# A change to a kernel

A Trainium2 kernel in raw Bass. Each change is traced through the code before it is run; then its result is given, and at the end why.

## The inputs

From the reference program:

~~~python
kernel_name = 'mk_seq_postln_d2_jaxref_r8_3cc907'
~~~

The reference program's inputs, by name, type and shape:

~~~text
L0_attn_x: float32 [4, 512, 128]
L0_attn_w_qkv: float32 [128, 384]
L0_attn_wo: float32 [128, 128]
L0_attn_lambda_q1: float32 [8]
L0_attn_lambda_q2: float32 [8]
L0_attn_lambda_k1: float32 [8]
L0_attn_lambda_k2: float32 [8]
L0_attn_norm_w: float32 [16, 8]
L0_ffn_w_gate: float32 [352, 128]
L0_ffn_w_up: float32 [352, 128]
L0_ffn_w_down: float32 [128, 352]
L1_attn_Wq: float32 [128, 1024]
L1_attn_bq: float32 [1024]
L1_attn_Wk: float32 [128, 256]
L1_attn_bk: float32 [256]
L1_attn_Wv: float32 [128, 256]
L1_attn_bv: float32 [256]
L1_attn_Wo: float32 [1024, 128]
L1_attn_bo: float32 [128]
L1_ffn_Wr: float32 [128, 8]
L1_ffn_br: float32 [8]
L1_ffn_ln_g: float32 [128]
L1_ffn_ln_b: float32 [128]
L1_ffn_W1: float32 [8, 128, 512]
L1_ffn_b1: float32 [8, 512]
L1_ffn_W2: float32 [8, 512, 128]
L1_ffn_b2: float32 [8, 128]
~~~

## The kernel

This version passes the check below. Parts that the changes do not touch are left out, as marked.

~~~python
from contextlib import ExitStack
import concourse.bass as bass
from concourse import mybir
ALU = mybir.AluOpType
ACT = mybir.ActivationFunctionType
AX = mybir.AxisListType.X
F32 = mybir.dt.float32
BF16 = mybir.dt.bfloat16
U32 = mybir.dt.uint32
P = 128
BATCH, T, E = 4, 512, 128
NT = T // P
H0, HD0 = 16, 8
NG = 8
HF = 4
NTERM = 6
Q_PART = (0, 0, 1, 1, 0, 2)
K_PART = (0, 1, 0, 1, 2, 0)
M_ROW = NTERM * 4
# ... lines 20 to 25 left out
PW = 1280
TSTEP, TW = 3 * P, 15 * P
NE, FF1 = 8, 512
LN_EPS = 1e-5
NEG = -1e30
EXPONENT = 0x7F800000
A_LEAD = 13
STEPS = [(s, c) for s in range(-4, 19) for c in range(4)]
def steps(r):
    return STEPS if r < 1 else [(s, c) for s, c in STEPS if s >= -1]
# ... lines 36 to 38 left out
def max_rows_at(s, c):
    return ((s + 1) // 2,) if c == 1 and s % 2 == 1 and -1 <= s <= 13 else ()
MAX_SLOT, ROW_SLOT = {}, {}
# ... lines 42 to 45 left out
        ROW_SLOT[_g] = len(MAX_SLOT) + len(ROW_SLOT)
SLOTS = len(MAX_SLOT) + len(ROW_SLOT)
# ... lines 48 to 55 left out
AV_PARTS = {}
for _m in range(16):
    for _u, _at in enumerate(((_m + 1, 1), (_m + 1, 2), (_m + 1, 3), (_m + 2, 0) if _m % 2 == 0 else (_m + 1, 3))):
# ... lines 59 to 71 stand in the diff
SUM_SCALED = {6: 0, 7: 1, 9: 2, 10: 3}
TURN_LAG, OUT_LAG = 3, 7
V_FIRST, V_END = 5, NV + 4
# ... lines 75 to 83 left out
def banks0(r):
    return {-1: ((0, 1, 5), (2, 3, 6)), 0: ((0, 1, 6), (2, 3, 5))}.get(r, ((0, 1), (2, 3)))
def build(nc, x, w_qkv, wo, lq1, lq2, lk1, lk2, norm_w, w_gate, w_up, w_down,
# ... lines 87 to 92 stand in the diff
            return ctx.enter_context(nc.sbuf_tensor(name, shape, dt))
        def sem(name):
            return ctx.enter_context(nc.semaphore(name))
        cst = sb("cst", [P, P + HF + 1 + NE])
        ident = cst[:, 0:P]
# ... lines 98 to 113 left out
        wo1_sb = sb("wo1_sb", [P, 8, E])
        bqk = sb("bqk", [P, 2, 12])
        bv_sb = sb("bv_sb", [P, NKV * D1])
        bo_sb = sb("bo_sb", [P, E])
# ... lines 118 to 127 stand in the diff
        XP = sb("XP", [P, NT, E])
        ZB = sb("ZB", [P, NT, E])
        ZC = sb("ZC", [P, NT, E])
        xT = sb("xT", [P, T])
        xnT = sb("xnT", [P, T])
# ... lines 133 to 135 left out
        bnB, mvB, stB = sb("bnB", [P, NT, 6]), sb("mvB", [P, NT, 2]), sb("stB", [P, 2, NT])
        bnC, mvC, stC = sb("bnC", [P, NT, 6]), sb("mvC", [P, NT, 2]), sb("stC", [P, 2, NT])
        PROB = sb("PROB", [P, 2 * 4 * PW])
# ... lines 139 to 144 stand in the diff
        masks_in = PROB[:, 7712:8480].rearrange("p (a m n) -> p a m n", a=2, m=3)
        lam_in = PROB[:, 7680:7712].rearrange("p (a n) -> p a n", a=4)
        QREG = sb("QREG", [P, 8 * T])
# ... lines 148 to 150 left out
        hT = QREG[:, 2816:3584].rearrange("p (s c n) -> p s c n", s=2, c=3)
        q_sc = sb("q_sc", [P, 2, 88])
# ... lines 153 to 163 stand in the diff
        rem = RREG[:, 3 * T:5 * T].rearrange("p (c n) -> p c n", c=2)
        qst = sb("qst", [P, NG, T], BF16)
        kst = sb("kst", [P, NG, T], BF16)
# ... lines 167 to 170 left out
        mrow0 = sb("mrow0", [48, P], BF16)
# ... lines 172 to 182 left out
        rt = sb("rt", [P, 5, NT, NE])
        rs1 = sb("rs1", [P, 4, NT])
        ps = ctx.enter_context(nc.psum_tensor("ps", [P, 8, 512], F32))
        first_in, ffn_in, qk_in, weights_in = sem("first_in"), sem("ffn_in"), sem("qk_in"), sem("weights_in")
        setup_act, setup_pe, setup_dve, setup_pool = sem("setup_act"), sem("setup_pe"), sem("setup_dve"), sem("setup_pool")
        act_order, dve_order, pool_order = sem("act_order"), sem("dve_order"), sem("pool_order")
        x_in, xr_in = sem("x_in"), sem("xr_in")
        xn_turned, xnT_ready, proj0 = sem("xn_turned"), sem("xnT_ready"), sem("proj0")
        hi_ready, rem_ready, parts_ready = sem("hi_ready"), sem("rem_ready"), sem("parts_ready")
        parts_out, terms_in, v0_ready = sem("parts_out"), sem("terms_in"), sem("v0_ready")
        slot0_full, slot0_free = sem("slot0_full"), sem("slot0_free")
        parts0_ready, max0_in = sem("parts0_ready"), sem("max0_in")
        s0_ready, exp0_done, av0_done = sem("s0_ready"), sem("exp0_done"), sem("av0_done")
        o0_out, o0_turned, o0_kept = sem("o0_out"), sem("o0_turned"), sem("o0_kept")
        ms_ready, rms_ready, on_ready, y0_ready, att0_sum = (sem("ms_ready"), sem("rms_ready"), sem("on_ready"),
                                                             sem("y0_ready"), sem("att0_sum"))
        varB, stdB, lnB = sem("varB"), sem("stdB"), sem("lnB")
        varC, stdC, lnC = sem("varC"), sem("stdC"), sem("lnC")
        xs_ready, xq_ready, x_turned, xT_ready = sem("xs_ready"), sem("xq_ready"), sem("x_turned"), sem("xT_ready")
        gu_ready, silu_done, hid_done = sem("gu_ready"), sem("silu_done"), sem("hid_done")
        hs_ready, hq_ready, hid_turned, hT_ready = sem("hs_ready"), sem("hq_ready"), sem("hid_turned"), sem("hT_ready")
        down0, ffn_sum = sem("down0"), sem("ffn_sum")
        proj1, v1_ready, rope_ready, qk_ready = sem("proj1"), sem("v1_ready"), sem("rope_ready"), sem("qk_ready")
        a1_ready, max1_done, exp1_done, rcp1_ready = sem("a1_ready"), sem("max1_done"), sem("exp1_done"), sem("rcp1_ready")
        scaled1, scaled1_dve = sem("scaled1"), sem("scaled1_dve")
        turned1, kept1_dve, kept1_act = sem("turned1"), sem("kept1_dve"), sem("kept1_act")
# ... lines 209 to 217 stand in the diff
        def bcast(row, n):
# ... lines 219 to 225 stand in the diff
            for i, w in enumerate((w_gate, w_up)):
                ffn_loads.append((w_in[:, 384 * i:384 * i + 256].rearrange("p (c n) -> p c n", c=2),
                                  w[0:256, :].rearrange("(c p) n -> p c n", p=P)))
                ffn_loads.append((w_in[0:96, 384 * i + 256:384 * i + 384], w[256:FF0, :]))
            for i, v in enumerate((lq1, lk1, lq2, lk2)):
                ffn_loads.append((lam_in[:, i], bcast(v, HD0)))
            ffn_loads.append((nw_sb[:, :], bcast(norm_w, P)))
            qk_loads = [(wq_sb[:, 0], Wq), (wk_in[:, :], Wk)]
            loads = [
                (wo0_sb[:, :], wo), (rope_sb[:, :, :], rope),
                (wv_sb[:, :], Wv), (wo1_sb[:, :, :], Wo.rearrange("(c p) n -> p c n", p=P)),
# ... lines 237 to 248 stand in the diff
            for h in range(2):
                qk_loads.append((bqk[64 * h:64 * h + 64, 0, 8:12], bk_rows))
                for u in range(2):
                    to, of_ = 64 * h + 32 * u, 64 * h + 32 * (1 - u)
                    qk_loads.append((bqk[to:to + 32, 1, 0:8], bq_rows[of_:of_ + 32, :]))
                    qk_loads.append((bqk[to:to + 32, 1, 8:12], bk_rows[32 * (1 - u):32 * (1 - u) + 32, :]))
            def fetch(k):
                if k:
                    sp.wait_ge(xn_turned, k)
                sp.dma_start(ZC[:, :, :], x_rows[k]).then_inc(x_in, 16)
            def fetch_again(k):
                if k:
                    sp.wait_ge(att0_sum, k)
                sp.dma_start(XN[:, :, :], x_rows[k]).then_inc(xr_in, 16)
            def store_parts(k):
                if k:
                    sp.wait_ge(terms_in, 16 * 2 * HF * k)
                for c, part in enumerate((Q_PART, K_PART)):
                    sp.wait_ge(parts_ready, 2 * k + c + 1)
                    for t in range(NTERM):
                        dst = terms_dram[c, t].rearrange("d j g n -> (j g) d n")
                        sp.dma_start(dst, split[:, c, part[t]]).then_inc(parts_out, 16)
                sp.wait_ge(parts_out, 16 * 2 * NTERM * (k + 1))
            def load_terms(k):
                if k:
                    sp.wait_ge(av0_done, 32 * k)
                for c, dst in ((1, kst), (0, qst)):
# ... lines 276 to 287 stand in the diff
            for dst, src in ((cst[:, 0:P], const[:, 0:P]), (cst[:, P:], const[:, 3 * P:]), (wqkv_sb[:, :], w_qkv)):
                sp.dma_start(dst, src).then_inc(first_in, 16)
            fetch(0)
            sp.wait_ge(setup_pool, 2)
            for dst, src in ffn_loads:
                sp.dma_start(dst, src, allow_slow_non_contiguous=True).then_inc(ffn_in, 16)
            for dst, src in qk_loads:
                sp.dma_start(dst, src, allow_slow_non_contiguous=True).then_inc(qk_in, 16)
            n_loads[:] = [len(ffn_loads), len(qk_loads), len(loads)]
            store_parts(0)
            load_terms(0)
            fetch_again(0)
# ... lines 300 to 307 stand in the diff
                    fetch(r + 2)
                    store_parts(r + 2)
                    load_terms(r + 2)
                    fetch_again(r + 2)
            sp.wait_ge(row_out, 16 * BATCH)
        @block.gpsimd
        def _(pool):
            for i in range(2):
                pool.memset(w_in[96:128, 384 * i + 256:384 * i + 384], 0.0).then_inc(setup_pool, 1)
            pool.wait_ge(setup_pool, 2)
            pool.memset(v0[:, :, :, :], 0.0).then_inc(setup_pool, 1)
            pool.memset(kst[:, :, :], 1.0).then_inc(setup_pool, 1)
            pool.memset(eps[:, 0:1], LN_EPS).then_inc(setup_pool, 1)
# ... lines 321 to 327 stand in the diff
                own[0] += 1
            def settle():
                pool.wait_ge(pool_order, own[0])
# ... lines 331 to 340 left out
            def max_parts0(k, g):
                pool.wait_ge(slot0_free, SLOTS * k + MAX_SLOT[16 * g + 15] + 1)
                if g >= 2:
                    pool.wait_ge(slot0_full, SLOTS * k + ROW_SLOT[g - 2] + 1)
                if NG * k + g:
                    pool.wait_ge(parts0_ready, NG * k + g)
                three([mparts0[:, g % 2, 16 * i:16 * i + 16] for i in range(3)], mx0[:, g % 2], mrem0[:, :], parts0_ready)
            def scale_probs(r, v):
                pool.wait_ge(rcp1_ready, NV * r + v + 1)
                w = P * (v % 4 + 1)
                for half in range(1 if v % 4 == 3 else 2):
                    tile = prob1[:, half, P * (v % 4) * (v % 4 + 1) // 2:][:, 0:w]
                    pool.tensor_scalar(tile, tile, rsum1[:, 2 * v + half:2 * v + half + 1], None, ALU.mult).then_inc(scaled1, 1)
            def rope_sum(r, i):
# ... lines 355 to 357 left out
                pool.tensor_tensor(dst, ropeT[:, i % 2, 0], ropeT[:, i % 2, 1], ALU.add).then_inc(qk_ready, 1)
            def quantise(a, c, n, done):
# ... lines 360 to 365 left out
                step(pool.tensor_tensor(a, a, c, ALU.add))
                yield
                settle()
                step(pool.tensor_tensor(a, a, c, ALU.subtract))
                yield
# ... lines 371 to 378 stand in the diff
                for g in range(NG):
                    if k < BATCH:
                        max_parts0(k, g)
                    if hidden and g in (2, 3):
                        if g == 2:
# ... lines 384 to 389 stand in the diff
                        pool.wait_ge(xs_ready, k + 1)
                    next(rounds)
                if nx < BATCH and v in (10, 13):
                    split_next(nx, (v - 10) // 3)
            def attention1(r):
# ... lines 395 to 403 left out
                for v in range(len(SUM_SCALED), V_END):
                    if v < NV:
                        scale_probs(r, v)
                    if v == 10:
                        bow = bo_sb[:, :].rearrange("p (a n) -> p a n", a=1).broadcast_to([P, NT, E])
                        pool.tensor_tensor(X[:, :, :], X[:, :, :], bow, ALU.add).then_inc(bo_added, 1)
# ... lines 410 to 413 left out
            pool.wait_ge(weights_in, 16 * n_loads[2])
# ... lines 415 to 418 left out
        def _(dve):
            own = [0]
            def step(ins):
                ins.then_inc(dve_order, 1)
                own[0] += 1
            def settle():
                dve.wait_ge(dve_order, own[0])
# ... lines 426 to 432 left out
            def setup(ins):
                ins.then_inc(setup_dve, 1)
                n_setup[0] += 1
            def settle_setup():
                dve.wait_ge(setup_dve, n_setup[0])
            def scales(src, a, c, n, step, settle, done=None):
# ... lines 439 to 444 left out
                step(dve.tensor_scalar(r, r, 1.0 - 2.0 ** -24, None, ALU.mult)); settle()
                step(dve.tensor_tensor(blk(a), blk(src), r.rearrange("p (b a) -> p b a", a=1).broadcast_to([P, nb, QB]), ALU.mult)); settle()
                last = dve.tensor_scalar(c.bitcast(U32), a.bitcast(U32), EXPONENT, None, ALU.bitwise_and)
                if done is None:
                    step(last)
# ... lines 450 to 456 stand in the diff
            values_of_next(0, 6)
# ... lines 458 to 463 stand in the diff
            setup(dve.tensor_reduce(lam_s[:, 0:2], lam_w[:, :, :], AX, ALU.add))
            settle_setup()
            lam_at = n_setup[0]
            dve.wait_ge(setup_act, 1)
            setup(dve.scalar_tensor_tensor(lam[:, :], lam_s[:, 2:3], LAMBDA_INIT, lam_s[:, 3:4], ALU.add, ALU.subtract))
# ... lines 469 to 476 left out
            dve.wait_ge(qk_in, 16 * n_loads[1])
# ... lines 478 to 492 left out
            each = lambda t: t.rearrange("p (t a) -> p t a", a=1).broadcast_to([P, NT, NE])
            every = lambda t: t.rearrange("p (a n) -> p a n", a=1).broadcast_to([P, NT, NE])
            tiles = lambda bank: ps[:, bank, :].rearrange("p (t n) -> p t n", t=NT)
# ... lines 496 to 504 left out
            def scale(src, dst, mv, st, std, n, done):
                dve.wait_ge(std, n)
                step(dve.reciprocal(st[:, 1], st[:, 0])); settle()
                for t in range(NT):
                    ins = dve.tensor_scalar(dst[:, t], src[:, t], mv[:, t, 0:1], st[:, 1, t:t + 1], ALU.subtract, ALU.mult)
                    if t < NT - 1:
# ... lines 511 to 517 stand in the diff
                step(dve.tensor_reduce(q_sc[:, 0, at:at + n // QB], blocks(src), AX, ALU.max, apply_absolute_value=True))
            def block_scale(n):
                s, r = q_sc[:, 0, 0:n // QB], q_sc[:, 1, 0:n // QB]
# ... lines 521 to 523 left out
                step(dve.tensor_scalar(r, r, 1.0 - 2.0 ** -24, None, ALU.mult))
            def over_scale(src, a, n, at=0):
                r = q_sc[:, 1, at:at + n // QB].rearrange("p (b a) -> p b a", a=1).broadcast_to([P, n // QB, QB])
# ... lines 527 to 532 stand in the diff
                    dve.wait_ge(xn_turned, min(i + 3, BATCH))
                    dve.wait_ge(bo_added, i + 1)
                    dve.tensor_tensor(ZC[:, :, :], X[:, :, :], tiles(5), ALU.add).then_inc(att1_sum, 1)
                    dve.wait_ge(att1_sum, i + 1)
                    centre(ZC, bnC, mvC, varC)
                if (s, c) == (-1, 3):
                    if i:
                        dve.wait_ge(row_out, 16 * i)
                    scale(ZC, XP, mvC, stC, stdC, 3 * i + 1, lnC)
                if (s, c) == (0, 2):
                    dve.wait_ge(xc_turned, 2 * i + 1)
                    dve.tensor_copy(xTC[:, :], ps[:, 5, :]).then_inc(xTC_ready, 1)
                    centre(XP, bnC, mvC, varC)
                if (s, c) == (1, 0):
                    dve.wait_ge(logits_ready, i + 1)
                    step(dve.tensor_tensor(L, ps[:, 5, 0:NT * NE].rearrange("p (t n) -> p t n", t=NT), every(br_sb[:, :]), ALU.add)); settle()
                    step(dve.tensor_reduce(top, L, AX, ALU.max)); settle()
                    step(dve.tensor_tensor(IS, L, each(top), ALU.is_equal))
# ... lines 551 to 588 stand in the diff
                    scale(ZC, XP, mvC, stC, stdC, 3 * i + 3, lnC)
            def gated(r, t, bank):
                dve.wait_ge(silu_done, NT * r + t + 1)
                dve.tensor_tensor(hid[:, t], hid[:, t], ps[:, bank + 1, 0:FF0], ALU.mult).then_inc(hid_done, 1)
            def ffn_stream(s, c, r):
# ... lines 594 to 613 left out
                if (s, c) in DOWN_KEEP:
                    t = DOWN_KEEP[s, c]
                    dve.wait_ge(down0, NT * r + t + 1)
                    dve.tensor_tensor(ZB[:, t], XA[:, t], ps[:, 7, 384:512], ALU.add).then_inc(ffn_sum, 1)
# ... lines 618 to 622 left out
            def maxima0(s, c, k):
                max_banks = banks0(k - 1)[1]
                for n in maxima_at(s, c):
                    ga, j, qt = n // 16, n % 4, n % 16 // 4
                    col = 4 * j + qt
                    dve.wait_ge(slot0_full, SLOTS * k + MAX_SLOT[n] + 1)
                    if n % 16 == 0 and NG * k + ga >= 2:
                        dve.wait_ge(parts0_ready, NG * k + ga - 1)
                    dve.tensor_reduce(mx0[:, ga % 2, col:col + 1], ps[:, max_banks[MAX_SLOT[n] % len(max_banks)], :], AX, ALU.max,
                                      negate=True).then_inc(slot0_free, 1)
# ... lines 633 to 637 left out
            def overlap(r):
                k, i = r + 1, r - 1
                for s, c in steps(r):
                    if k < BATCH:
                        maxima0(s, c, k)
                    if 0 <= r < BATCH:
                        ffn_stream(s, c, r)
                    if 0 <= i < BATCH:
                        experts_stream(s, c, i)
                    if k < BATCH and (s, c) in O0_TURN:
                        g = O0_TURN[s, c]
                        dve.wait_ge(o0_turned, NG * k + g + 1)
                        src = ps[:, 7, :].rearrange("p (q j r) -> p q j r", q=NT, j=HF)[:, :, :, 0:HD0 + 1]
                        dve.tensor_copy(oall_g[:, NT * g:NT * g + NT], src).then_inc(o0_kept, 1)
# ... lines 652 to 685 left out
            def input0(k, v):
# ... lines 687 to 703 left out
                rows = lambda t: t.rearrange("p t n -> p (t n)")
# ... lines 705 to 794 left out
            dve.wait_ge(weights_in, 16 * n_loads[2])
# ... lines 796 to 799 left out
        def _(act):
            def turn_next(k, bank=7):
                act.wait_ge(xn_turned, k + 1)
                act.copy(xnT[:, :], ps[:, bank, :]).then_inc(xnT_ready, 1)
# ... lines 804 to 810 left out
            def std_b(n):
                act.wait_ge(varB, n)
                act.activation(stB[:, 0], mvB[:, :, 1], ACT.Sqrt, bias=eps[:, 0:1]).then_inc(stdB, 1)
            def std_c(n):
                act.wait_ge(varC, n)
                act.activation(stC[:, 0], mvC[:, :, 1], ACT.Sqrt, bias=eps[:, 0:1]).then_inc(stdC, 1)
            EX, OG = rt[:, 1], rt[:, 4]
            def experts_stream(s, c, i):
                if (s, c) == (-1, 1):
                    std_c(3 * i + 1)
                if (s, c) == (0, 3):
                    std_c(3 * i + 2)
# ... lines 823 to 833 stand in the diff
                act.wait_ge(gu_ready, NT * r + t + 1)
                act.activation(hid[:, t], ps[:, bank, 0:FF0], ACT.Silu).then_inc(silu_done, 1)
# ... lines 836 to 850 left out
            def overlap(r):
                k, i = r + 1, r - 1
                s0_banks = banks0(r)[0]
                for s, c in steps(r):
                    if k < BATCH:
                        if 0 <= s < 16:
                            if c in (0, 2) and s >= 2:
                                act.wait_ge(av0_done, 32 * k + 2 * (s - 2) + 1 + c // 2)
                            if c == 0 and s == 0 and k >= 2:
                                act.wait_ge(av1_done, 8 * (k - 1))
                            for q in (8 * s + 2 * c, 8 * s + 2 * c + 1):
                                act.wait_ge(s0_ready, 128 * k + q + 1)
                                act.activation(prob0[:, s % 2, q % 4, q % 8 // 4], ps[:, s0_banks[q % len(s0_banks)], :], ACT.Exp,
                                               scale=float(HD0) ** -0.5).then_inc(exp0_done, 1)
                        if (s, c) in O0_OUT:
                            g = O0_OUT[s, c]
                            act.wait_ge(av0_done, 32 * k + 4 * (g + 1))
                            if g >= 4:
                                act.wait_ge(o0_turned, NG * k + g - 3)
                            elif k:
                                act.wait_ge(y0_ready, k)
                            act.copy(osb[:, g % 4], ps[:, 4, :]).then_inc(o0_out, 1)
                    if 0 <= r < BATCH:
                        ffn_stream(s, c, r)
                    if 0 <= i < BATCH:
                        experts_stream(s, c, i)
# ... lines 877 to 941 left out
            act.wait_ge(weights_in, 16 * n_loads[2])
# ... lines 943 to 946 left out
        def _(pe):
            half = lambda i: slice(64 * i, 64 * i + 64)
            def turn_next(k, bank=7):
                pe.wait_ge(x_in, 16 * (k + 1))
                if k:
                    pe.wait_ge(o0_kept, NG * k)
# ... lines 953 to 955 left out
            def project_next(k, c, bank=7):
# ... lines 957 to 960 left out
                pe.matmul(ps[:, bank, :], wqkv_sb[:, c * E:(c + 1) * E], xnT[:, :], start=True, stop=True).then_inc(proj0, 1)
# ... lines 962 to 966 left out
            def transpose_tiles(src, bank, done):
                for t in range(NT):
                    ins = pe.transpose(ps[:, bank, P * t:P * (t + 1)], src[:, t, :], ident)
                ins.then_inc(done, 1)
            def experts_stream(s, c, i):
                if (s, c) == (0, 1):
                    pe.wait_ge(lnC, 3 * i + 1)
                    transpose_tiles(XP, 5, xc_turned)
                if (s, c) == (0, 3):
                    pe.wait_ge(xTC_ready, i + 1)
# ... lines 977 to 1013 stand in the diff
                else:
                    pe.wait_ge(hid_done, NT * r + t)
# ... lines 1016 to 1039 left out
            def scores0(s, c, k):
                max_banks = banks0(k - 1)[1]
                nm = len(max_banks)
                for n in maxima_at(s, c):
                    j, qt, at = n % 4, n % 16 // 4, MAX_SLOT[n]
                    rows = slice(32 * j, 32 * j + M_ROW)
# ... lines 1046 to 1049 left out
                    if at >= nm:
                        pe.wait_ge(slot0_free, SLOTS * k + at - nm + 1)
                    pe.matmul(ps[:, max_banks[at % nm], :], qst[rows, n // 16, P * qt:P * (qt + 1)], kst[rows, n // 16, :],
                              start=True, stop=True).then_inc(slot0_full, 1)
                for g in max_rows_at(s, c):
                    at = ROW_SLOT[g]
                    pe.wait_ge(parts0_ready, NG * k + g + 1)
                    pe.wait_ge(slot0_free, SLOTS * k + at - nm + 1)
                    pe.transpose(ps[:, max_banks[at % nm], :].bitcast(BF16)[0:48, 0:P], mparts0[:, g % 2], identb).then_inc(slot0_full, 1)
            def overlap(r):
# ... lines 1060 to 1062 left out
                for s, c in steps(r):
                    if k < BATCH:
                        if 0 <= s < 16:
# ... lines 1066 to 1068 left out
                            for q in (8 * s + 2 * c, 8 * s + 2 * c + 1):
                                j, kt = q % 4, 2 * (s % 2) + q % 8 // 4
                                rows = slice(32 * j, 32 * j + M_ROW + 3)
# ... lines 1072 to 1245 left out
def shape_constants(np):
    p = np.arange(P)
    const = np.zeros((P, 3 * P + HF + 1 + NE), np.float32)
# ... lines 1249 to 1258 left out
def kernel(**inputs):
# ... lines 1260 to 1265 left out
    const, rope = shape_constants(_np)
    given = [(name, _np.ascontiguousarray(inputs[name])) for name in _INS] + [("const", const), ("rope", rope)]
    for name, a in given:
        arrays[f"in_{name}_dram"] = a
        args.append(nc.dram_tensor(f"in_{name}_dram", a.shape, _mybir.dt.from_np(a.dtype), kind="ExternalInput").ap())
    args.append(nc.dram_tensor("out_0_dram", (BATCH, T, E), F32, kind="ExternalOutput").ap())
# ... lines 1272 to 1274 left out
~~~

## The check

Each version is built for the chip and then run in the instruction-level simulator with its race detector on. The run must end, and the outputs must be finite and agree with the reference within bounds. A version can fail by a data race, a semaphore race, a deadlock, NaN or inf, wrong values, a read of memory that it has not written, or a refusal by the build. The simulator fills memory that was never written with NaN and refuses most reads of bytes that still belong to an earlier tile.

## Change 1, to the kernel above

~~~diff
--- before.py
+++ after.py
@@ -59,13 +59,21 @@
         AV_PARTS.setdefault(_at, []).append((_m, _u))
 O0_TURN = {(10, 2): 0, (11, 2): 1, (12, 0): 2, (12, 2): 3, (13, 0): 4, (14, 0): 5, (15, 3): 6, (17, 3): 7}
 O0_OUT = {(2 * g + 3, 0): g for g in range(NG)}
-UP, OUT, COMBINE = {}, {}, {}
-for _n in range(8 * NE):
-    _at = 11 + 57 * _n // (8 * NE)
-    _table = (UP, OUT)[_n % 8 // 4]
-    _table.setdefault((_at // 4, _at % 4), []).append((_n // 8, _n % 4))
-    if _n % 8 == 7:
-        COMBINE[(_at + 1) // 4, (_at + 1) % 4] = _n // 8
+NBLK = (T + NE * (P - 1)) // P
+WROW = 2 * FF1 + FF1 // P
+WBUFS = 4
+N_POOL_SETUP = 9 + 4 + NBLK + 2 * NE - 1
+GROUPS = [range(g, min(g + 4, NBLK)) for g in range(0, NBLK, 4)]
+def at_step(x):
+    return x // 4, x % 4
+def weights_uses(i, j):
+    b = j % WBUFS
+    return i * len(range(b, NBLK, WBUFS)) + j // WBUFS + 1
+UP = {at_step(25 + 3 * j): j for j in range(NBLK)}
+OUT = {at_step(27 + 3 * j): j for j in range(NBLK)}
+Y_KEEP = {at_step(28 + 3 * g[-1]): n for n, g in enumerate(GROUPS)}
+XS_TURN = {(5, 0): 0, (5, 2): 1, (6, 0): 2}
+XS_KEEP = {(5, 1): 0, (5, 3): 1, (6, 1): 2}
 QK_ORDER = (8, 0, 1, 9, 2, 3, 10, 4, 5, 11, 6, 7)
 NV = 32
 QK_SCORES = {4: 0, 5: 1, 7: 2, 8: 3, 10: 4}
@@ -87,6 +95,9 @@
           Wq, bq, Wk, bk, Wv, bv, Wo, bo, Wr, br, ln_g, ln_b, W1, b1, W2, b2, const, rope, out):
     x_rows = x.rearrange("b (t p) e -> b p t e", p=P)
     out_rows = out.rearrange("b (t p) e -> b p t e", p=P)
+    xs_dram = nc.dram_tensor("xs_sorted", (NBLK * P, E), F32, kind="Internal").ap()
+    ys_dram = nc.dram_tensor("ys_sorted", (NBLK * P, E), F32, kind="Internal").ap()
+    wpack_dram = nc.dram_tensor("expert_w", (NE, P, WROW), F32, kind="Internal").ap()
     terms_dram = nc.dram_tensor("qk_terms", (2, NTERM, 4, HF, NG, T), BF16, kind="Internal").ap()
     with ExitStack() as ctx:
         def sb(name, shape, dt=F32):
@@ -118,10 +129,32 @@
         wr_sb = sb("wr_sb", [P, NE])
         br_sb = sb("br_sb", [P, NE])
         lng = sb("lng", [P, 2])
-        w1_sb = sb("w1_sb", [P, NE, FF1])
-        w2_sb = sb("w2_sb", [P, NE, FF1 // P, E])
-        b1_sb = sb("b1_sb", [P, NE, FF1 // P])
-        b2_sb = sb("b2_sb", [NE, E])
+        tri, ones = sb("tri", [P, P], BF16), sb("ones", [P, P], BF16)
+        one = sb("one", [1, P])
+        tab = sb("tab", [P, 4 + NBLK + NE * NE])
+        full, at_block = tab[:, 0:4], tab[:, 4:4 + NBLK]
+        below = tab[:, 4 + NBLK:].rearrange("p (e f) -> p e f", e=NE)
+        EXREG = sb("EXREG", [P, NE * WROW])
+        w_all = EXREG[:, :].rearrange("p (e n) -> p e n", e=NE)
+        wbuf = EXREG[:, 0:WBUFS * WROW].rearrange("p (b n) -> p b n", b=WBUFS)
+        ex = [WBUFS * WROW]
+        def part_of_ex(n):
+            ex[0] += n
+            return EXREG[:, ex[0] - n:ex[0]]
+        xs = part_of_ex(NBLK * P).rearrange("p (j n) -> p j n", j=NBLK)
+        ys = xs
+        xsT = part_of_ex(NBLK * P)
+        b2buf = part_of_ex(WBUFS * P)
+        over = part_of_ex(4 * NE).rearrange("p (e k) -> p e k", e=NE)
+        nblk, first, last = part_of_ex(NE), part_of_ex(NE), part_of_ex(NE)
+        lower = part_of_ex(NE * NE).rearrange("p (e f) -> p e f", e=NE)
+        ended = part_of_ex(NBLK * NE).rearrange("p (j e) -> p j e", e=NE)
+        ebf = part_of_ex(NBLK)
+        slot = part_of_ex(NT * NE).rearrange("p (t e) -> p t e", t=NT)
+        posf = part_of_ex(NT)
+        ohb = sb("ohb", [P, NT, NE], BF16)
+        pos = sb("pos", [P, NT], U32)
+        eb = sb("eb", [1, NBLK], mybir.dt.int32)
         XN = sb("XN", [P, NT, E])
         XA = sb("XA", [P, NT, E])
         X = sb("X", [P, NT, E])
@@ -139,6 +172,7 @@
         prob0 = PROB[:, 0:2 * HF * 2 * T].rearrange("p (s j k n) -> p s j k n", s=2, j=HF, k=2)
         prob1 = PROB[:, 0:2 * PW].rearrange("p (h n) -> p h n", h=2)
         probT = PROB[:, 2 * PW:2 * PW + 4 * TW].rearrange("p (s h n) -> p s h n", s=2, h=2)
+        tri_in = PROB[:, 8480:8480 + P]
         w_in = PROB[:, 0:1120]
         w_qn = PROB[:, 1120:2240]
         wk_in = PROB[:, 7168:7424]
@@ -153,11 +187,10 @@
         MREG = sb("MREG", [P, 6 * T])
         k1 = MREG[:, 0:4 * T].rearrange("p (g n) -> p g n", g=NKV)
         v1 = MREG[:, 4 * T:6 * T].rearrange("p (t n) -> p t n", t=NT)
-        hE = MREG[:, 0:4 * T].rearrange("p (f n) -> p f n", f=4)
+        hE = MREG[:, 0:2 * T].rearrange("p (s f n) -> p s f n", s=2, f=4)
         hid = MREG[:, 0:1408].rearrange("p (t n) -> p t n", t=NT)
         hl = MREG[:, 0:1408]
-        acc = MREG[:, 4 * T:5 * T].rearrange("p (t n) -> p t n", t=NT)
-        ohT = MREG[0:NE, 5 * T:6 * T]
+        yg = MREG[:, 2 * T:3 * T].rearrange("p (t n) -> p t n", t=NT)
         RREG = sb("RREG", [P, 5 * T])
         ropeT = RREG[:, 0:4 * T].rearrange("p (s u n) -> p s u n", s=2, u=2)
         split = RREG[:, 0:3 * T].bitcast(BF16).rearrange("p (c s n) -> p c s n", c=2, s=3)
@@ -209,9 +242,14 @@
         av1_done, oT_ready = sem("av1_done"), sem("oT_ready")
         y1_ready, att1_sum, bo_added = sem("y1_ready"), sem("att1_sum"), sem("bo_added")
         xc_turned, xTC_ready, logits_ready, lc_ready = sem("xc_turned"), sem("xTC_ready"), sem("logits_ready"), sem("lc_ready")
-        le_ready, oh_ready, oh_turned, ohT_ready = sem("le_ready"), sem("oh_ready"), sem("oh_turned"), sem("ohT_ready")
-        xe_ready, up_ready, relu_done, down1 = sem("xe_ready"), sem("up_ready"), sem("relu_done"), sem("down1")
-        comb_done, bias2_ready, moe_sum = sem("comb_done"), sem("bias2_ready"), sem("moe_sum")
+        le_ready, oh_ready, rank_ready, eb_ready, pos_ready = (sem("le_ready"), sem("oh_ready"), sem("rank_ready"),
+                                                               sem("eb_ready"), sem("pos_ready"))
+        wpack_out, xs_first, xs_out, xs_in, xsT_ready = (sem("wpack_out"), sem("xs_first"), sem("xs_out"), sem("xs_in"),
+                                                         sem("xsT_ready"))
+        wb_in = [sem(f"wb{b}_in") for b in range(WBUFS)]
+        xs_turned = sem("xs_turned")
+        up_ready, relu_done, down1 = sem("up_ready"), sem("relu_done"), sem("down1")
+        y_kept, ys_out, yg_in, moe_sum = sem("y_kept"), sem("ys_out"), sem("yg_in"), sem("moe_sum")
         row_out = sem("row_out")
         n_loads, lam_ready, quantised = [0, 0, 0], [0], [0]
         block = ctx.enter_context(nc.Block())
@@ -219,7 +257,7 @@
             return bass.AP(tensor=row.tensor, offset=row.offset, ap=[[0, P], [1, n]])
         @block.sync
         def _(sp):
-            ffn_loads = [(w_in[:, 768:1120], w_down)]
+            ffn_loads = [(w_in[:, 768:1120], w_down), (tri_in, const[:, P:2 * P])]
             for half in range(2):
                 for a in range(2):
                     ffn_loads.append((masks_in[64 * half:64 * half + 64, a].rearrange("p m n -> p (m n)"), const[64 * a:64 * a + 64, 0:3 * P]))
@@ -237,12 +275,11 @@
                 (bv_sb[:, :], bcast(bv, NKV * D1)), (bo_sb[:, :], bcast(bo, E)),
                 (wr_sb[:, :], Wr), (br_sb[:, :], bcast(br, NE)),
                 (lng[:, 0:1], ln_g.rearrange("(p a) -> p a", a=1)), (lng[:, 1:2], ln_b.rearrange("(p a) -> p a", a=1)),
-                (w1_sb[:, :, :], W1.rearrange("e d f -> d e f")),
-                (w2_sb[:, :, :, :], W2.rearrange("e (c p) d -> p e c d", p=P)),
-                (b2_sb[:, :], b2),
+                (w_all[:, :, 0:FF1], W1.rearrange("e d f -> d e f")),
             ]
             for c in range(FF1 // P):
-                loads.append((b1_sb[:, :, c], b1.rearrange("e (c p) -> c p e", p=P)[c]))
+                loads.append((w_all[:, :, FF1 + E * c:FF1 + E * (c + 1)], W2.rearrange("e (c p) d -> c p e d", p=P)[c]))
+                loads.append((w_all[:, :, 2 * FF1 + c], b1.rearrange("e (c p) -> c p e", p=P)[c]))
             bq_rows = bq.rearrange("(c p) -> p c", p=P)
             bk_rows = bk.rearrange("(g p) -> p g", p=D1)
             qk_loads.append((bqk[:, 0, 0:8], bq_rows))
@@ -276,12 +313,47 @@
                     for j in range(HF):
                         src = terms_dram[c].rearrange("t d j g n -> j (t d) g n")[j]
                         sp.dma_start(dst[32 * j:32 * j + M_ROW], src).then_inc(terms_in, 16)
-            def max_rows0(k):
-                for g in range(NG):
-                    sp.wait_ge(slot0_free, SLOTS * k + ROW_SLOT[g] + 1)
-                    for i in range(3):
-                        sp.dma_start(qst[M_ROW + i::32, g, :], mrow0[16 * i:16 * i + 16, :]).then_inc(max0_in, 16)
-                    sp.wait_ge(max0_in, 48 * (NG * k + g + 1))
+            def max_rows0(k, g):
+                sp.wait_ge(slot0_free, SLOTS * k + ROW_SLOT[g] + 1)
+                for i in range(3):
+                    sp.dma_start(qst[M_ROW + i::32, g, :], mrow0[16 * i:16 * i + 16, :]).then_inc(max0_in, 16)
+                sp.wait_ge(max0_in, 48 * (NG * k + g + 1))
+            def pack_weights():
+                sp.wait_ge(weights_in, 16 * n_loads[2])
+                sp.dma_start(wpack_dram.rearrange("e p n -> p e n"), w_all).then_inc(wpack_out, 16)
+                sp.dma_start(xs_dram, x.rearrange("b t e -> (b t) e")[0:NBLK * P]).then_inc(xs_first, 16)
+                sp.wait_ge(wpack_out, 16)
+            def fetch_weights(i, j):
+                if j < WBUFS:
+                    sp.wait_ge(eb_ready, i + 1)
+                else:
+                    sp.wait_ge(down1, NBLK * i + j - WBUFS + 1)
+                e = sp.value_load(eb[0:1, j:j + 1], min_val=0, max_val=NE - 1)
+                sp.dma_start(wbuf[:, j % WBUFS], wpack_dram[bass.ds(e, 1)].rearrange("a p n -> p (a n)")).then_inc(wb_in[j % WBUFS], 16)
+                sp.dma_start(b2buf[0:1, P * (j % WBUFS):P * (j % WBUFS + 1)], b2[bass.ds(e, 1), :]).then_inc(wb_in[j % WBUFS], 16)
+            def experts_stream(s, c, i):
+                if (s, c) == (2, 2):
+                    for j in range(WBUFS):
+                        fetch_weights(i, j)
+                if (s, c) == (4, 2):
+                    sp.wait_ge(xs_out, 16 * NT * (i + 1))
+                    for g in GROUPS:
+                        sp.dma_start(xs[:, g[0]:g[-1] + 1], xs_dram[P * g[0]:P * (g[-1] + 1)].rearrange("(j p) n -> p j n", p=P)).then_inc(xs_in, 16)
+                if (s, c) in OUT and OUT[s, c] + WBUFS < NBLK:
+                    fetch_weights(i, OUT[s, c] + WBUFS)
+                if (s, c) in Y_KEEP:
+                    n = Y_KEEP[s, c]
+                    g = GROUPS[n]
+                    sp.wait_ge(y_kept, len(GROUPS) * i + n + 1)
+                    sp.dma_start(ys_dram[P * g[0]:P * (g[-1] + 1)].rearrange("(j p) n -> p j n", p=P), ys[:, g[0]:g[-1] + 1]).then_inc(ys_out, 16)
+            def overlap(r):
+                k, i = r + 1, r - 1
+                for s, c in steps(r):
+                    if k < BATCH:
+                        for g in max_rows_at(s, c):
+                            max_rows0(k, g)
+                    if 0 <= i < BATCH:
+                        experts_stream(s, c, i)
             def give_out(i):
                 sp.wait_ge(lnC, 3 * (i + 1))
                 sp.dma_start(out_rows[i], XP[:, :, :]).then_inc(row_out, 16)
@@ -300,8 +372,9 @@
             for dst, src in loads:
                 sp.dma_start(dst, src, allow_slow_non_contiguous=True).then_inc(weights_in, 16)
             for r in range(-1, BATCH + 1):
-                if r + 1 < BATCH:
-                    max_rows0(r + 1)
+                overlap(r)
+                if r < 0:
+                    pack_weights()
                 if 1 <= r:
                     give_out(r - 1)
                 if r + 2 < BATCH:
@@ -321,7 +394,17 @@
             pool.memset(eps[:, 1:2], RMS_EPS).then_inc(setup_pool, 1)
             pool.wait_ge(setup_pool, 6)
             pool.memset(v0[:, :, :, HD0:HD0 + 1], 1.0).then_inc(setup_pool, 1)
-            pool.wait_ge(setup_pool, 7)
+            pool.memset(ones[:, :], 1.0).then_inc(setup_pool, 1)
+            pool.memset(one[:, :], 1.0).then_inc(setup_pool, 1)
+            for n in range(4):
+                pool.memset(full[:, n:n + 1], float(P * n)).then_inc(setup_pool, 1)
+            for n in range(NBLK):
+                pool.memset(at_block[:, n:n + 1], float(n)).then_inc(setup_pool, 1)
+            for e in range(NE):
+                pool.memset(below[:, e, e:], 0.0).then_inc(setup_pool, 1)
+                if e:
+                    pool.memset(below[:, e, 0:e], 1.0).then_inc(setup_pool, 1)
+            pool.wait_ge(setup_pool, N_POOL_SETUP)
             own = [0]
             def step(ins):
                 ins.then_inc(pool_order, 1)
@@ -371,8 +454,19 @@
                 settle()
                 pool.tensor_tensor(blk(a), blk(a), wide(q_sc[:, 0, 0:nb]), ALU.mult).then_inc(done, 1)
                 yield
+            def sort_tokens(i):
+                if i == 0:
+                    pool.wait_ge(xs_first, 16)
+                pool.wait_ge(lnC, 3 * i + 2)
+                pool.wait_ge(pos_ready, i + 1)
+                for t in range(NT):
+                    pool.indirect_dma_start(xs_dram, bass.IndirectOffsetOnAxis(ap=pos[:, t:t + 1], axis=0), ZC[:, t, :], None).then_inc(xs_out, 16)
+            def unsort_tokens(i):
+                pool.wait_ge(ys_out, 16 * len(GROUPS) * (i + 1))
+                for t in range(NT):
+                    pool.indirect_dma_start(yg[:, t, :], None, ys_dram, bass.IndirectOffsetOnAxis(ap=pos[:, t:t + 1], axis=0)).then_inc(yg_in, 16)
             def overlap(r):
-                k = r + 1
+                k, i = r + 1, r - 1
                 hidden = 0 <= r < BATCH
                 if hidden:
                     rounds = quantise(ha, hc, 1408, hq_ready)
@@ -384,6 +478,10 @@
                             pool.wait_ge(hs_ready, r + 1)
                         next(rounds)
                         next(rounds)
+                    if 0 <= i < BATCH and g == 2:
+                        sort_tokens(i)
+                if 0 <= i < BATCH:
+                    unsort_tokens(i)
             def turn(k, nx, v, rounds):
                 if k < BATCH and 25 <= v < 29:
                     if v == 25:
@@ -450,7 +548,7 @@
                     settle()
                 else:
                     last.then_inc(done, 1)
-            dve.wait_ge(setup_pool, 7)
+            dve.wait_ge(setup_pool, N_POOL_SETUP)
             dve.wait_ge(first_in, 48)
             rest_of_next(0, 0, 6)
             rest_of_next(0, 1, 7)
@@ -458,6 +556,7 @@
             dve.wait_ge(ffn_in, 16 * n_loads[0])
             setup(dve.tensor_copy(identb, ident))
             setup(dve.tensor_copy(pick[:, :, :, :], masks_in))
+            setup(dve.tensor_scalar(tri[:, :], tri_in, 0.0, None, ALU.is_lt))
             for i in range(2):
                 setup(dve.tensor_tensor(lam_w[:, i], lam_in[:, 2 * i], lam_in[:, 2 * i + 1], ALU.mult))
             settle_setup()
@@ -511,7 +610,7 @@
                         step(ins)
                 ins.then_inc(done, 1)
                 dve.wait_ge(done, n)
-            L, EX, IS, OH, OG = (rt[:, i] for i in range(5))
+            L, EX, IS, OG = (rt[:, i] for i in (0, 1, 2, 4))
             top, se, gate, mw = (rs1[:, i] for i in range(4))
             blocks = lambda t: t.rearrange("p (b q) -> p b q", q=QB)
             def block_max(src, n, at=0):
@@ -527,6 +626,25 @@
                 return dve.tensor_tensor(blocks(a), blocks(src), r, ALU.mult)
             def powers(a, c):
                 return dve.tensor_scalar(c.bitcast(U32), a.bitcast(U32), EXPONENT, None, ALU.bitwise_and)
+            def places(i):
+                count = ps[:, 5, NE * NT:NE * (NT + 1)]
+                rows = lambda t, n: t.rearrange("p (e k) -> p e k", k=1).broadcast_to([P, NE, n])
+                cols = lambda t, n: t.rearrange("p (k e) -> p k e", k=1).broadcast_to([P, n, t.shape[1]])
+                step(dve.tensor_tensor(over, rows(count, 4), cols(full, NE), ALU.is_gt)); settle()
+                step(dve.tensor_reduce(nblk, over, AX, ALU.add)); settle()
+                step(dve.tensor_tensor(lower, below, cols(nblk, NE), ALU.mult)); settle()
+                step(dve.tensor_reduce(first, lower, AX, ALU.add)); settle()
+                step(dve.tensor_tensor(last, first, nblk, ALU.add)); settle()
+                blocks_end = last.rearrange("p (k e) -> p k e", k=1).broadcast_to([P, NBLK, NE])
+                block = at_block.rearrange("p (j k) -> p j k", k=1).broadcast_to([P, NBLK, NE])
+                step(dve.tensor_tensor(ended, blocks_end, block, ALU.is_le)); settle()
+                step(dve.tensor_reduce(ebf, ended, AX, ALU.add)); settle()
+                dve.tensor_scalar(eb[:, :], ebf[0:1, :], float(NE - 1), None, ALU.min).then_inc(eb_ready, 1)
+                before = ps[:, 5, 0:NE * NT].rearrange("p (t e) -> p t e", t=NT)
+                step(dve.scalar_tensor_tensor(slot, cols(first, NT), float(P), before, ALU.mult, ALU.add)); settle()
+                step(dve.tensor_tensor(slot, slot, ohb[:, :, :], ALU.mult)); settle()
+                step(dve.tensor_reduce(posf, slot, AX, ALU.add)); settle()
+                dve.tensor_copy(pos[:, :], posf).then_inc(pos_ready, 1)
             def experts_stream(s, c, i):
                 if (s, c) == (-1, 0):
                     dve.wait_ge(y1_ready, i + 1)
@@ -551,38 +669,37 @@
                     dve.tensor_tensor(OG, L, each(top), ALU.subtract).then_inc(lc_ready, 1); settle()
                     step(dve.tensor_tensor(IS, IS, every(rank), ALU.mult)); settle()
                     step(dve.tensor_reduce(mw, IS, AX, ALU.max)); settle()
-                    step(dve.tensor_tensor(OH, IS, each(mw), ALU.is_equal)); settle()
+                    dve.tensor_tensor(ohb[:, :, :], IS, each(mw), ALU.is_equal).then_inc(oh_ready, 1)
                 if (s, c) == (1, 2):
                     scale(XP, ZC, mvC, stC, stdC, 3 * i + 2, lnC)
-                if (s, c) == (1, 3):
+                if (s, c) == (2, 0):
+                    dve.wait_ge(rank_ready, i + 1)
+                    if i:
+                        dve.wait_ge(down1, NBLK * i)
+                    places(i)
+                if (s, c) == (2, 3):
                     dve.wait_ge(le_ready, i + 1)
                     step(dve.tensor_reduce(se, EX, AX, ALU.add)); settle()
                     step(dve.reciprocal(gate, se)); settle()
-                    dve.tensor_tensor(OG, OH, each(gate), ALU.mult).then_inc(oh_ready, 1)
-                if (s, c) == (2, 0):
-                    dve.wait_ge(xc_turned, 2 * i + 2)
-                    dve.tensor_scalar(xnT[:, :], ps[:, 5, :], lng[:, 0:1], lng[:, 1:2], ALU.mult, ALU.add).then_inc(xe_ready, 1)
-                if (s, c) == (2, 2):
-                    dve.wait_ge(oh_turned, i + 1)
-                    dve.tensor_copy(ohT, ps[0:NE, 5, :]).then_inc(ohT_ready, 1)
-                    dve.wait_ge(oh_ready, i + 1)
-                if (s, c) in COMBINE:
-                    e = COMBINE[s, c]
-                    dve.wait_ge(down1, NE * i + e + 1)
-                    if e:
-                        dve.wait_ge(comb_done, NT * (NE * i + e))
+                if (s, c) in XS_KEEP:
+                    n = XS_KEEP[s, c]
+                    g = GROUPS[n]
+                    dve.wait_ge(xs_turned, len(GROUPS) * i + n + 1)
+                    dve.tensor_scalar(xsT[:, P * g[0]:P * (g[-1] + 1)], ps[:, 5 + n % 2, 0:P * len(g)], lng[:, 0:1], lng[:, 1:2],
+                                      ALU.mult, ALU.add).then_inc(xsT_ready, 1)
+                if (s, c) in Y_KEEP:
+                    n = Y_KEEP[s, c]
+                    g = GROUPS[n]
+                    dve.wait_ge(down1, NBLK * i + g[-1] + 1)
+                    dve.tensor_copy(ys[:, g[0]:g[-1] + 1], ps[:, 6, 0:P * len(g)].rearrange("p (j n) -> p j n", n=P)).then_inc(y_kept, 1)
+                if (s, c) == (17, 2):
+                    dve.wait_ge(yg_in, 16 * NT * (i + 1))
                     for t in range(NT):
-                        src, g = ps[:, 6, t * P:(t + 1) * P], OG[:, t, e:e + 1]
-                        if e == 0:
-                            ins = dve.tensor_scalar(acc[:, t], src, g, None, ALU.mult)
-                        else:
-                            ins = dve.scalar_tensor_tensor(acc[:, t], src, g, acc[:, t], ALU.mult, ALU.add)
-                        ins.then_inc(comb_done, 1)
-                if (s, c) == (17, 2):
-                    dve.wait_ge(bias2_ready, i + 1)
-                    dve.wait_ge(comb_done, NT * NE * (i + 1))
-                    step(dve.tensor_tensor(ZC[:, :, :], XP[:, :, :], tiles(6), ALU.add)); settle()
-                    dve.tensor_tensor(ZC[:, :, :], ZC[:, :, :], acc, ALU.add).then_inc(moe_sum, 1)
+                        ins = dve.scalar_tensor_tensor(ZC[:, t], yg[:, t], gate[:, t:t + 1], XP[:, t], ALU.mult, ALU.add)
+                        if t < NT - 1:
+                            step(ins)
+                    ins.then_inc(moe_sum, 1)
+                    settle()
                     dve.wait_ge(moe_sum, i + 1)
                     centre(ZC, bnC, mvC, varC)
                 if (s, c) == (18, 0):
@@ -823,11 +940,14 @@
                 if (s, c) == (1, 1):
                     act.wait_ge(lc_ready, i + 1)
                     act.activation(EX, OG, ACT.Exp).then_inc(le_ready, 1)
-                for e, f in UP.get((s, c), ()):
-                    act.wait_ge(up_ready, 32 * i + 4 * e + f + 1)
-                    if NE * i + e:
-                        act.wait_ge(down1, NE * i + e)
-                    act.activation(hE[:, f], ps[:, 5 + f % 2, :], ACT.Relu, bias=b1_sb[:, e, f:f + 1]).then_inc(relu_done, 1)
+                if (s, c) in UP:
+                    j = UP[s, c]
+                    act.wait_ge(up_ready, NBLK * i + j + 1)
+                    if NBLK * i + j >= 2:
+                        act.wait_ge(down1, NBLK * i + j - 1)
+                    for f in range(4):
+                        act.activation(hE[:, j % 2, f], ps[:, 5, P * f:P * (f + 1)], ACT.Relu,
+                                       bias=wbuf[:, j % WBUFS, 2 * FF1 + f:2 * FF1 + f + 1]).then_inc(relu_done, 1)
                 if (s, c) == (17, 3):
                     std_c(3 * i + 3)
             def silu(r, t, bank):
@@ -977,37 +1097,47 @@
                     for t in range(NT):
                         ins = pe.matmul(ps[:, 5, NE * t:NE * (t + 1)], xTC[:, P * t:P * (t + 1)], wr_sb[:, :], start=True, stop=True)
                     ins.then_inc(logits_ready, 1)
-                if (s, c) == (1, 3):
-                    pe.wait_ge(lnC, 3 * i + 2)
-                    pe.wait_ge(lc_ready, i + 1)
-                    transpose_tiles(ZC, 5, xc_turned)
-                if (s, c) == (2, 1):
+                if (s, c) == (1, 2):
                     pe.wait_ge(oh_ready, i + 1)
-                    pe.wait_ge(xe_ready, i + 1)
                     for t in range(NT):
-                        ins = pe.transpose(ps[0:NE, 5, P * t:P * (t + 1)], rt[:, 4, t], ident)
-                    ins.then_inc(oh_turned, 1)
-                for e, f in UP.get((s, c), ()):
-                    if (e, f) == (0, 0):
-                        pe.wait_ge(ohT_ready, i + 1)
-                    if f == 1 and e:
-                        pe.wait_ge(comb_done, NT * (NE * i + e))
-                    if f >= 2 or e:
-                        pe.wait_ge(relu_done, 32 * i + 4 * e + f - 1)
-                    pe.matmul(ps[:, 5 + f % 2, :], w1_sb[:, e, P * f:P * (f + 1)], xnT[:, :], start=True, stop=True).then_inc(up_ready, 1)
-                for e, t in OUT.get((s, c), ()):
-                    if t == 0:
-                        pe.wait_ge(relu_done, 32 * i + 4 * (e + 1))
+                        for u in range(t):
+                            pe.matmul(ps[:, 5, NE * t:NE * (t + 1)], ones[:, :], ohb[:, u], start=(u == 0), stop=False)
+                        pe.matmul(ps[:, 5, NE * t:NE * (t + 1)], tri[:, :], ohb[:, t], start=(t == 0), stop=True)
+                    for t in range(NT):
+                        ins = pe.matmul(ps[:, 5, NE * NT:NE * (NT + 1)], ones[:, :], ohb[:, t], start=(t == 0), stop=(t == NT - 1))
+                    ins.then_inc(rank_ready, 1)
+                if (s, c) in XS_TURN:
+                    n = XS_TURN[s, c]
+                    if n == 0:
+                        pe.wait_ge(xs_in, 16 * len(GROUPS) * (i + 1))
+                    if n == 2:
+                        pe.wait_ge(xsT_ready, len(GROUPS) * i + 1)
+                    for j in GROUPS[n]:
+                        ins = pe.transpose(ps[:, 5 + n % 2, P * (j % 4):P * (j % 4 + 1)], xs[:, j], ident)
+                    ins.then_inc(xs_turned, 1)
+                if (s, c) in UP:
+                    j = UP[s, c]
+                    b = j % WBUFS
+                    pe.wait_ge(wb_in[b], 32 * weights_uses(i, j))
+                    if j == 0:
+                        pe.wait_ge(xsT_ready, len(GROUPS) * (i + 1))
+                    else:
+                        pe.wait_ge(relu_done, 4 * (NBLK * i + j))
                     for f in range(4):
-                        ins = pe.matmul(ps[:, 6, P * t:P * (t + 1)], hE[:, f, P * t:P * (t + 1)], w2_sb[:, e, f, :],
-                                        start=(f == 0), stop=(f == 3))
-                    if t == NT - 1:
-                        ins.then_inc(down1, 1)
-                if (s, c) == (17, 1):
-                    pe.wait_ge(comb_done, NT * NE * (i + 1))
-                    for t in range(NT):
-                        ins = pe.matmul(ps[:, 6, P * t:P * (t + 1)], ohT[:, P * t:P * (t + 1)], b2_sb[:, :], start=True, stop=True)
-                    ins.then_inc(bias2_ready, 1)
+                        ins = pe.matmul(ps[:, 5, P * f:P * (f + 1)], wbuf[:, b, P * f:P * (f + 1)], xsT[:, P * j:P * (j + 1)],
+                                        start=True, stop=True)
+                    ins.then_inc(up_ready, 1)
+                if (s, c) in OUT:
+                    j = OUT[s, c]
+                    b = j % WBUFS
+                    pe.wait_ge(relu_done, 4 * (NBLK * i + j + 1))
+                    if j % 4 == 0 and j:
+                        pe.wait_ge(y_kept, len(GROUPS) * i + j // 4)
+                    for f in range(4):
+                        pe.matmul(ps[:, 6, P * (j % 4):P * (j % 4 + 1)], hE[:, j % 2, f], wbuf[:, b, FF1 + E * f:FF1 + E * (f + 1)],
+                                  start=(f == 0), stop=False)
+                    pe.matmul(ps[:, 6, P * (j % 4):P * (j % 4 + 1)], one[:, :], b2buf[0:1, P * b:P * (b + 1)],
+                              start=False, stop=True).then_inc(down1, 1)
             def gate_up(r, t, bank):
                 if t == 0:
                     pe.wait_ge(xT_ready, 2 * r + 1)
~~~

### Trace

1. The diff, hunk by hunk.
- Constants: `UP`, `OUT` become block schedules and `COMBINE` goes; `NBLK`, `WROW`, `WBUFS`, `N_POOL_SETUP`, `GROUPS`, `XS_TURN`, `XS_KEEP`, `Y_KEEP` are new.
- DRAM: `xs_dram`, `ys_dram`, `wpack_dram`.
- SBUF: `w1_sb`, `w2_sb`, `b1_sb`, `b2_sb` go; `EXREG` and its parts, `tri`, `ones`, `one`, `tab`, `ohb`, `pos`, `eb` come; `tri_in` in PROB; `hE` shrinks, `yg` replaces `acc` and `ohT` in MREG.
- Semaphores: `oh_turned`, `ohT_ready`, `xe_ready`, `comb_done`, `bias2_ready` go; rank, sort, weight and gather semaphores come.
- SP: packed loads, `pack_weights`, `fetch_weights`, `overlap`.
- Pool: more memsets, `sort_tokens`, `unsort_tokens`.
- DVE: `tri`, `places`, new branches at (2,0), (2,3), XS_KEEP, Y_KEEP, (17,2); the waits at (1,3), (2,0), (2,2) and the combine go.
- ACT: `UP` per block.
- PE: ranks at (1,2), XS_TURN, UP, OUT with banks 5 and 6; the transposes at (1,3) and (2,1) and the bias matmul go.

2. Sizes. NBLK = (512 + 8*127)//128 = 11, WROW = 1028, so EXREG is 8224 words. The parts run 4112, 5520 (`xs`), 6928 (`xsT`), 7440 (`b2buf`), then 32+24+64+88+11+32+4 to 7695, which fits. Removed SBUF is 33408 bytes and added is 32896+256+256+512+316+64+16+44 = 34360, a growth of 952 bytes; the total cannot be formed from the printed lines.

3. Setup count. Seven memsets stood before; `ones` and `one` give 9, `full` 13, `at_block` 24, `below` 8+7 gives 39. N_POOL_SETUP = 9+4+11+16-1 = 39, so it matches. PROB has 10240 words and `tri_in` ends at 8608, past `masks_in`.

4. Does the packing leave `EXREG` before it is reused? `sp.wait_ge(wpack_out, 16)` precedes `fetch(1)`, whose `x_in` leads through PE to DVE, and `places` first runs in r = 1. The reads are ordered before the rewrites.

5. Ranks in bank 5. Group t uses `start=(u == 0)`, with `tri` starting only for t = 0. Per the Trainium skill's PSUM page a starting matmul clears the bits of the whole bank and not the data; the groups here run one after another, so finished sums survive. Logits are read before `oh_ready`, on which PE waits. `places` takes one PSUM input per instruction. With `full` = 0, 128, 256, 384 the block count is the ceiling of count/128, and `first` sums earlier experts through `below`.

6. Weight buffers. For b = 0, 1, 2 there are three uses a row and for b = 3 two (j = 3, 7), as `weights_uses` counts. Two DMAs of 16 make 32 per use. A refill at j >= 4 waits for `down1` of block j-4. Could the first four of a new row overwrite buffers in use? DVE does `dve.wait_ge(down1, NBLK * i)` ahead of `eb_ready`, so no.

7. Banks 5 and 6 in the experts. UP j = 0 waits `xsT_ready` 3(i+1), after the reads of XS_KEEP; j = 1 waits relu_done 4*(11i+1); j = 10 waits 4*(11i+10). OUT j = 4 and j = 8 wait `y_kept` 3i+1 and 3i+2. `hE[:, j % 2]` is rewritten only after `down1` 11i+j-1, that is, block j-2. These close.

8. Scatter and gather. `sort_tokens` waits lnC 3i+2 and `pos_ready`, and for row 0 `xs_first`. `xs_dram` gets all 1408 rows from x, so padding is finite. `ys_dram` gets all 11 blocks from the three groups before `ys_out` reaches 48(i+1). DVE waits `yg_in` 64(i+1) before overwriting ZC, which is after the scatters have read it. How the detector treats four indirect writes to one DRAM tensor is not shown.

9. Now the waits tied to removed instructions. Removed from PE at (1,3): `transpose_tiles(ZC, 5, xc_turned)`. Removed from DVE at (2,0): `dve.wait_ge(xc_turned, 2 * i + 2)`. What still increments `xc_turned`? PE at (0,1): `pe.wait_ge(lnC, 3 * i + 1)` and `transpose_tiles(XP, 5, xc_turned)`, where `ins.then_inc(done, 1)` adds one per call. The new transposes of XS_TURN add to `xs_turned` instead. One increment a row remains, where two stood.

10. Who still waits on it? The DVE branch at (0,2) lies between two hunks and is untouched: `dve.wait_ge(xc_turned, 2 * i + 1)`, then `dve.tensor_copy(xTC[:, :], ps[:, 5, :]).then_inc(xTC_ready, 1)`. Values by row:
- i = 0 (r = 1): PE has added 1, the wait needs 1, and it passes.
- i = 1 (r = 2): PE at (0,1) brings the total to 2, the wait needs 3.
- i = 3 would need 7 with a total of 4.

11. Can a third increment arrive while DVE stands at r = 2, (0,2)? The next would be PE's (0,1) of i = 2, which needs lnC 3*2+1 = 7. `lnC` is incremented by `scale(..., lnC)` on DVE: three for row 0, then one at (-1,3) of row 1, so 4. The stalled DVE cannot raise it. PE itself stops at (0,3) on `pe.wait_ge(xTC_ready, i + 1)` = 2, while that semaphore is 1. BATCH is 4, so r = 2 is reached.

12. Is the increment hidden in lines left out? All branches of PE's `experts_stream` appear between the kernel and the diff, and none beyond (0,1) names `xc_turned`. The `bufs`-like count of weights or bank choice cannot help, since the semaphore is simply short by one.

13. Remaining places. SP order in `overlap` puts the row DMA of group 2 at (3,1) before the wait on `xs_out` at (4,2), and group 3 at (5,1) after it; PE needs group 3 only from about s = 6, so no extra cycle shows in row 0. The position of `hs_ready` inside DVE's `ffn_stream` is left out, so pool's arrival at `sort_tokens` cannot be dated fully. The 44 `value_load` registers on SP are a builder matter that the Trainium skill does not say anything about.

14. Weighing. The certain fault is the one in steps 9 to 11: it holds on every schedule, in the second expert row. A build refusal over dynamic slices or registers, or a detector complaint about the scatters in the first row, would come sooner but nothing printed supports either. The forecast is a hang, with DVE waiting for `xc_turned` 3 that stays at 2 and PE waiting for `xTC_ready` 2.

Verdict before the run: it deadlocks (chance of passing: 3 in 100).

### Result

The version deadlocked.

~~~text
DeadlockException: Deadlock detected!
simulate(): machine quiescent with 57 timeline(s) still parked — deadlock:
  core 0 I-13165: parked on SemWait { wait: SyncWait { sync_type: semaphore, id: 175, ant_name: Some("xTC_ready"), wait_mode: sem_ge_imm, wait_value: Some(2), wait_reg: None }, receive_overhead_ns: 29 }
  core 0 I-1932: parked on SemWait { wait: SyncWait { sync_type: semaphore, id: 123, ant_name: Some("slot0_free"), wait_mode: sem_ge_imm, wait_value: Some(458), wait_reg: None }, receive_overhead_ns: 8 }
  core 0 I-4543: parked on SemWait { wait: SyncWait { sync_type: semaphore, id: 174, ant_name: Some("xc_turned"), wait_mode: sem_ge_imm, wait_value: Some(3), wait_reg: None }, receive_overhead_ns: 7 }
~~~

## Trying a fix

Steps 9 to 11 found this fault. The park on `xc_turned` at 3 is the DVE wait at (0,2) with `i` = 1; the park on `xTC_ready` at 2 is PE's at (0,3). The `slot0_free` park at 458 is likely downstream. The wait must count one increment per row.

~~~diff
--- before.py
+++ after.py
@@ -659,5 +659,5 @@
                     scale(ZC, XP, mvC, stC, stdC, 3 * i + 1, lnC)
                 if (s, c) == (0, 2):
-                    dve.wait_ge(xc_turned, 2 * i + 1)
+                    dve.wait_ge(xc_turned, i + 1)
                     dve.tensor_copy(xTC[:, :], ps[:, 5, :]).then_inc(xTC_ready, 1)
                     centre(XP, bnC, mvC, varC)
~~~

PE adds one to `xc_turned` per row, so `i + 1` is met by exactly the transposes that fill bank 5, and the next increment comes only after later `lnC` steps of DVE. No space or instruction is added. Rows 1 to 3 now run the expert stage for the first time, so reuse of `wbuf`, `xs`, `xs_dram` and banks 5 and 6 across rows could show a hidden fault; the printed waits order each, so a pass is likely. Chance of passing: 77 in 100.

The patched version passed the check.

The pass confirms that the wait alone was wrong and that its count closes all four rows; it was not run on a chip. The patch cures the fault, adds no order and gives up nothing of the change. One phrase is false: "Rows 1 to 3 now run the expert stage for the first time". Row 1 had begun it, since PE's transposes at (0,1) came before the park at (0,3). The claim that "the printed waits order each" rested in part on left-out lines: what fills bank 5 before the DVE wait on `y1_ready` in the next row is not printed.

## Why change 1 failed

The rule is in the code: a wait must be reachable by the increments that remain. Before the change, the second `transpose_tiles` call in each row, at (1,3), made `2 * i + 1` correct.

A chip would hang too: the Trainium skill's page on debugging hangs lists an unsatisfiable semaphore wait as a cause (not run on a chip).

The trace in hindsight. The forecast of a deadlock was right. Steps 9 to 11 decided it, and they hold: the message confirms both predicted waits.

Recounted and right: 39 memsets, 7695 words of `EXREG`, growth of 952 bytes, and uses of 3, 3, 3 and 2 per weight buffer.

Step 13 rested on left-out lines for `hs_ready` and on the builder for the 44 `value_load` calls; step 8 left open how the indirect writes are checked. The patched version, which differs only in the wait, passed with all three in place. That settles them for the simulator, not for a chip.

To carry over. When a change removes an instruction that increments a cumulative semaphore, recount the increments per row and test every remaining wait on that semaphore, including waits in untouched lines, at the second row and not only the first.
